# A change to a kernel

A Trainium2 kernel in Tile. Each change is traced through the code before it is run; then its result is given, and at the end why.

## The reference

~~~python
import numpy as np
import jax
import jax.numpy as jnp
def _softmax(x, axis=-1):
    return jax.nn.softmax(x, axis=axis)
def _gelu(x):
    return jax.nn.gelu(x, approximate=True)
def _silu(x):
    return jax.nn.silu(x)
def _sigmoid(x):
    return jax.nn.sigmoid(x)
def _layernorm(x, axis=-1, eps=1e-05):
    m = jnp.mean(x, axis=axis, keepdims=True)
    v = jnp.var(x, axis=axis, keepdims=True)
    return (x - m) / jnp.sqrt(v + eps)
def _scatter_add(tgt, idx, src, axis=0):
    return tgt.at[idx].add(src)
def _segment_sum(src, seg, n):
    return jax.ops.segment_sum(src, seg, n)
kernel_name = 'mk_cond_seq_d2_seqx_r4_95e627'
def setup_inputs(seed: int=0):
    np.random.seed(seed)
    _w = jnp.asarray
    def _rec_inputs():
        import jax
        import jax.numpy as jnp
        _rk = jax.random.key(seed)
        x = 1.648e-05 + 1 * jax.random.normal(jax.random.fold_in(_rk, 1), (4, 512, 288), jnp.float32)
        _lenS = 512 - jax.random.randint(jax.random.fold_in(_rk, 7), (4,), 0, max(1, 512 // 4) + 1, jnp.int32)
        _lenS2 = 512 - jax.random.randint(jax.random.fold_in(_rk, 8), (4,), 0, max(1, 512 // 4) + 1, jnp.int32)
        cond_1152 = 0.00914911 + 1.00357 * jax.random.normal(jax.random.fold_in(_rk, 11), (4, 288), jnp.float32)
        return (x, cond_1152)
    x, cond_1152 = _rec_inputs()
    def _L0_cond_setup():
        import jax, jax.numpy as jnp
        import numpy as np
        NUM_HEADS = 16
        NUM_EXPERTS = 4
        TOP_K = 2
        LN_EPS = 1e-06
        def _ln(h):
            mu = jnp.mean(h, axis=-1, keepdims=True)
            var = jnp.var(h, axis=-1, keepdims=True)
            return (h - mu) * jax.lax.rsqrt(var + LN_EPS)
        def _modulate(h, shift, scale):
            return h * (1.0 + scale[:, None, :]) + shift[:, None, :]
        key = jax.random.key(seed)
        ks = jax.random.split(key, 12)
        B, N, C = (8, 256, 288)
        H = 4 * C
        E = NUM_EXPERTS
        s = 0.02
        return {'x': jax.random.normal(ks[0], (B, N, C), jnp.float32), 'c': jax.random.normal(ks[1], (B, C), jnp.float32), 'w_adaln': jax.random.normal(ks[2], (C, 6 * C), jnp.float32) * s, 'b_adaln': jnp.zeros((6 * C,), jnp.float32), 'w_qkv': jax.random.normal(ks[3], (C, 3 * C), jnp.float32) * s, 'b_qkv': jnp.zeros((3 * C,), jnp.float32), 'w_proj': jax.random.normal(ks[4], (C, C), jnp.float32) * s, 'b_proj': jnp.zeros((C,), jnp.float32), 'w_gate': jax.random.normal(ks[5], (C, E), jnp.float32) * s, 'w1': jax.random.normal(ks[6], (E, C, H), jnp.float32) * s, 'b1': jnp.zeros((E, H), jnp.float32), 'w2': jax.random.normal(ks[7], (E, H, C), jnp.float32) * s, 'b2': jnp.zeros((E, C), jnp.float32)}
    _L0_cond_all = _L0_cond_setup()
    _L0_cond_in = {k: v for k, v in _L0_cond_all.items() if k in ('w_adaln', 'b_adaln', 'w_qkv', 'b_qkv', 'w_proj', 'b_proj', 'w_gate', 'w1', 'b1', 'w2', 'b2')}
    del _L0_cond_all
    def _L1_cond_setup():
        import jax, jax.numpy as jnp
        import numpy as np
        from jax.scipy.linalg import expm
        N, D, COND_DIM = (288, 64, 288)
        B, T = (16, 256)
        def _rotation(cond, W, b):
            v = jax.nn.silu(cond) @ W.T + b
            iu, ju = jnp.triu_indices(D, k=1)
            A = jnp.zeros((cond.shape[0], D, D), dtype=v.dtype)
            A = A.at[:, iu, ju].set(v).at[:, ju, iu].set(-v)
            return expm(A)
        key = jax.random.key(seed)
        k1, k2, k3, k4, k5 = jax.random.split(key, 5)
        x = jax.random.normal(k1, (B, T, N), dtype=jnp.float32)
        cond = jax.random.normal(k2, (B, COND_DIM), dtype=jnp.float32)
        P = jax.random.normal(k3, (N, D), dtype=jnp.float32)
        n_skew = D * (D - 1) // 2
        bound = 1.0 / np.sqrt(COND_DIM)
        W = jax.random.uniform(k4, (n_skew, COND_DIM), minval=-bound, maxval=bound, dtype=jnp.float32)
        b = jax.random.uniform(k5, (n_skew,), minval=-bound, maxval=bound, dtype=jnp.float32)
        return {'x': x, 'cond': cond, 'P': P, 'W': W, 'b': b}
    _L1_cond_all = _L1_cond_setup()
    _L1_cond_in = {k: v for k, v in _L1_cond_all.items() if k in ('P', 'W', 'b')}
    del _L1_cond_all
    return {'x': x, 'cond_1152': cond_1152, 'L0_cond_w_adaln': _L0_cond_in['w_adaln'], 'L0_cond_b_adaln': _L0_cond_in['b_adaln'], 'L0_cond_w_qkv': _L0_cond_in['w_qkv'], 'L0_cond_b_qkv': _L0_cond_in['b_qkv'], 'L0_cond_w_proj': _L0_cond_in['w_proj'], 'L0_cond_b_proj': _L0_cond_in['b_proj'], 'L0_cond_w_gate': _L0_cond_in['w_gate'], 'L0_cond_w1': _L0_cond_in['w1'], 'L0_cond_b1': _L0_cond_in['b1'], 'L0_cond_w2': _L0_cond_in['w2'], 'L0_cond_b2': _L0_cond_in['b2'], 'L1_cond_P': _L1_cond_in['P'], 'L1_cond_W': _L1_cond_in['W'], 'L1_cond_b': _L1_cond_in['b']}
def reference(x, cond_1152, L0_cond_w_adaln, L0_cond_b_adaln, L0_cond_w_qkv, L0_cond_b_qkv, L0_cond_w_proj, L0_cond_b_proj, L0_cond_w_gate, L0_cond_w1, L0_cond_b1, L0_cond_w2, L0_cond_b2, L1_cond_P, L1_cond_W, L1_cond_b):
    import jax
    import jax.numpy as jnp
    def _L0_cond_ref(x, c, w_adaln, b_adaln, w_qkv, b_qkv, w_proj, b_proj, w_gate, w1, b1, w2, b2):
        import jax, jax.numpy as jnp
        import numpy as np
        NUM_HEADS = 16
        NUM_EXPERTS = 4
        TOP_K = 2
        LN_EPS = 1e-06
        def _ln(h):
            mu = jnp.mean(h, axis=-1, keepdims=True)
            var = jnp.var(h, axis=-1, keepdims=True)
            return (h - mu) * jax.lax.rsqrt(var + LN_EPS)
        def _modulate(h, shift, scale):
            return h * (1.0 + scale[:, None, :]) + shift[:, None, :]
        B, N, C = x.shape
        nh = NUM_HEADS
        hd = C // nh
        mod = jax.nn.silu(c) @ w_adaln + b_adaln
        sh_msa, sc_msa, g_msa, sh_mlp, sc_mlp, g_mlp = jnp.split(mod, 6, axis=-1)
        h = _modulate(_ln(x), sh_msa, sc_msa)
        qkv = (h @ w_qkv + b_qkv).reshape(B, N, 3, nh, hd).transpose(2, 0, 3, 1, 4)
        q, k, v = (qkv[0], qkv[1], qkv[2])
        attn = jax.nn.softmax(jnp.einsum('bhqd,bhkd->bhqk', q, k) * hd ** (-0.5), axis=-1)
        o = jnp.einsum('bhqk,bhkd->bhqd', attn, v).transpose(0, 2, 1, 3).reshape(B, N, C)
        o = o @ w_proj + b_proj
        x = x + g_msa[:, None, :] * o
        xn = _modulate(_ln(x), sh_mlp, sc_mlp)
        xf = xn.reshape(-1, C)
        gate_logits = xf @ w_gate
        topk_logits, topk_idx = jax.lax.top_k(gate_logits, TOP_K)
        gates = jax.nn.softmax(topk_logits, axis=-1)
        cw = jnp.sum(jax.nn.one_hot(topk_idx, NUM_EXPERTS, dtype=xf.dtype) * gates[..., None], axis=1)
        hmid = jax.nn.gelu(jnp.einsum('tc,ech->eth', xf, w1) + b1[:, None, :], approximate=True)
        eo = jnp.einsum('eth,ehc->etc', hmid, w2) + b2[:, None, :]
        moe = jnp.einsum('te,etc->tc', cw, eo).reshape(B, N, C)
        return x + g_mlp[:, None, :] * moe
    def _L1_cond_ref(x, cond, P, W, b):
        import jax, jax.numpy as jnp
        import numpy as np
        from jax.scipy.linalg import expm
        N, D, COND_DIM = (288, 64, 288)
        B, T = (16, 256)
        def _rotation(cond, W, b):
            v = jax.nn.silu(cond) @ W.T + b
            iu, ju = jnp.triu_indices(D, k=1)
            A = jnp.zeros((cond.shape[0], D, D), dtype=v.dtype)
            A = A.at[:, iu, ju].set(v).at[:, ju, iu].set(-v)
            return expm(A)
        U, _ = jnp.linalg.qr(P)
        R = _rotation(cond, W, b)
        z = jnp.einsum('btn,nd->btd', x, U)
        z_rot = jnp.einsum('btd,bde->bte', z, R)
        x_rot = x + jnp.einsum('btd,nd->btn', z_rot - z, U)
        return x_rot
    x = _L0_cond_ref(x, cond_1152, L0_cond_w_adaln, L0_cond_b_adaln, L0_cond_w_qkv, L0_cond_b_qkv, L0_cond_w_proj, L0_cond_b_proj, L0_cond_w_gate, L0_cond_w1, L0_cond_b1, L0_cond_w2, L0_cond_b2)
    x = _L1_cond_ref(x, cond_1152, L1_cond_P, L1_cond_W, L1_cond_b)
    return x
~~~

## The kernel

This version passes the check below. Parts that the changes do not touch are left out, as marked.

~~~python
import math
from contextlib import ExitStack
import concourse.bass as bass
import concourse.tile as tile
from concourse import mybir
from concourse.bass import ds, ts
from concourse.masks import make_identity
from concourse._compat import with_exitstack
F32 = mybir.dt.float32
I32 = mybir.dt.int32
AF = mybir.ActivationFunctionType
ALU = mybir.AluOpType
AX = mybir.AxisListType
PSUM = bass.MemoryType.PSUM
DRAM = bass.MemoryType.DRAM
P = 128
HD = 18
HQ = 32
# ... lines 19 to 22 left out
HALVES = 2
CAPS = (640, 576, 576, 512)
FIRST = (0, 640, 1216, 1792)
SLOTS = 2304
ROW = 288 + 2 * 4
# ... lines 28 to 65 left out
):
    nc = tc.nc
    B, N, C = x.shape
    CC = C // 3
    NK = 3
    NT = N // P
    TT = B * NT
    NG = w_qk.shape[2] // P
    NH = NG * 4
    E, _, H = w1.shape
    NF = H // P
# ... lines 77 to 79 left out
    const = ctx.enter_context(tc.tile_pool(name="const", bufs=1))
    big = ctx.enter_context(tc.tile_pool(name="big", bufs=1))
# ... lines 82 to 85 left out
    nc.gpsimd.affine_select(
# ... lines 87 to 90 left out
        base=-HD,
        pattern=[[-HQ, 4], [0, HQ]],
        channel_multiplier=1,
# ... lines 94 to 99 left out
    xs = big.tile([P, TT, C], F32, name="xs")
# ... lines 101 to 136 left out
    with tc.tile_pool(name="ada", bufs=1) as ada, tc.tile_pool(
# ... lines 138 to 183 left out
    with tc.tile_pool(name="skew", bufs=1, side="right") as skew, tc.tile_pool(
# ... lines 185 to 204 left out
        at = 0
# ... lines 206 to 217 left out
    with ExitStack() as s1:
# ... lines 219 to 221 left out
        small = s1.enter_context(tc.tile_pool(name="small", bufs=4))
# ... lines 223 to 417 left out
        def route(b):
# ... lines 419 to 448 left out
            m2, k2 = top(2)
# ... lines 450 to 464 left out
        NN = B * NG
# ... lines 466 to 488 left out
    with ExitStack() as s2:
        rot = s2.enter_context(tc.tile_pool(name="rot", bufs=1))
        rs2 = s2.enter_context(tc.tile_pool(name="rs2", bufs=2))
        hp = s2.enter_context(tc.tile_pool(name="hp", bufs=2))
        accp = s2.enter_context(tc.tile_pool(name="accp", bufs=1))
        fin = s2.enter_context(tc.tile_pool(name="fin", bufs=1))
        dram = s2.enter_context(tc.tile_pool(name="dram", bufs=1, space=DRAM))
# ... lines 496 to 515 left out
        half = rot.tile([D, 1], F32, name="half")
# ... lines 517 to 617 left out
        for k in range(SQUARINGS):
# ... lines 619 to 626 left out
            for i in range(2):
                nc.vector.copy_predicated(
                    XY[:, i],
                    need[:, k, :].bitcast(I32).unsqueeze(2).to_broadcast([D, B, D]),
# ... lines 631 to 653 left out
        acc = accp.tile([P, TT, C], F32, name="acc")
        for b in range(B):
# ... lines 656 to 658 left out
            cwT = fin.tile([E, N], F32, tag="cwT", name=f"cwT{b}")
# ... lines 660 to 664 left out
        def expert(e, b):
            w1s, w2s = weights[e], weights2[e]
            hm = hp.tile([P, NF, N], F32, tag="hm", name=f"hm{e}{b}")
            for f in range(NF):
# ... lines 669 to 677 left out
                nc.scalar.activation(
                    hm[:, f, :], ph, AF.Gelu_apprx_tanh, bias=b1s[:, e, f : f + 1]
                )
            for t in range(NT):
                po = ps_o.tile([P, C], F32, tag="o", name=f"pe{e}{b}{t}")
                for f in range(NF):
                    nc.tensor.matmul(
                        po,
                        hm[:, f, ts(t, P)],
# ... lines 687 to 699 left out
        def finish(b):
            for t in range(NT):
                i = b * NT + t
                nc.vector.tensor_mul(acc[:, i, :], acc[:, i, :], gates[:, 1, b, :])
                nc.vector.tensor_add(xs[:, i, :], xs[:, i, :], acc[:, i, :])
            xT = fin.tile([CC, NK, N], F32, tag="xT", name=f"xT{b}")
            for k in range(NK):
                pt = ps_f.tile([P, N], F32, tag="f", name=f"pxT{b}{k}")
                for t in range(NT):
                    nc.tensor.transpose(
                        pt[:CC, ts(t, P)], xs[:, b * NT + t, ds(k * CC, CC)], ident
# ... lines 711 to 721 left out
            zT = fin.tile([D, N], F32, tag="zT", name=f"zT{b}")
            nc.scalar.copy(zT, pz[:D, :])
            for t in range(NT):
                po = ps_o.tile([P, C], F32, tag="o", name=f"py{b}{t}")
                nc.tensor.matmul(po, zT[:, ts(t, P)], uT, start=True, stop=True)
                nc.vector.tensor_add(
                    xs[:, b * NT + t, :], po, xs[:, b * NT + t, :]
                )
            nc.sync.dma_start(
                out=out[b].rearrange("(t p) c -> p t c", p=P),
                in_=xs[:, b * NT : (b + 1) * NT, :],
# ... lines 733 to 766 left out
):
    nc = tc.nc
    B, N, C = x.shape
    CC = C // 3
    NK = 3
    NT = N // P
    TT = B * NT
    NG = w_qk.shape[2] // P
    NH = NG * 4
    E, _, H = w1.shape
    NF = H // P
# ... lines 778 to 791 left out
    const = ctx.enter_context(tc.tile_pool(name="const", bufs=1))
    big = ctx.enter_context(tc.tile_pool(name="big", bufs=1))
    ident = const.tile([P, P], F32, name="ident")
    make_identity(nc, ident)
    neghalf = const.tile([P, NT], F32, name="neghalf")
    nc.gpsimd.memset(neghalf, -0.5)
    xs = big.tile([P, TT, C], F32, name="xs")
# ... lines 799 to 801 left out
    UR = big.tile([CC, NK, B, D], F32, name="UR")
    stat = big.tile([P, 2, B * NG], F32, name="stat")
    norms = big.tile([P, BH + 1], F32, name="norms")
    XY = big.tile([2 * D, 2, BH, D], F32, name="XY")
    modT = big.tile([CC, 2, NK, B], F32, name="modT")
    gates = big.tile([P, 2, B, C], F32, name="gates")
    dram = ctx.enter_context(tc.tile_pool(name="dram", bufs=1, space=DRAM))
    slots = [dram.tile([SLOTS, ROW], F32, name=f"slots{h}") for h in range(HALVES)]
    chosen = [
        dram.tile([B * N // HALVES * 2, C], F32, name=f"chosen{h}")
        for h in range(HALVES)
    ]
    brow = [const.tile([P, E + 1], I32, name=f"brow{h}") for h in range(HALVES)]
    b1r = const.tile([P, HALVES, E, NF], F32, name="b1r")
    numbers, wxs = {}, []
    def expert_weights(i):
        w1s = wxs[0].tile([P, 2, H], F32, tag="w1s", name=f"w1s{i}")
        w1r = wxs[0].tile([P, NF // 2 + 1, P], F32, tag="w1r", name=f"w1r{i}")
# ... lines 820 to 827 left out
        w = w1[ds(numbers[i], 1)]
# ... lines 829 to 832 left out
        for g in range(4):
            part = blocks[:, g // 2 :: 2, :]
            nc.sync.dma_start(out=w1r[ts(g, HQ), : part.shape[1], :], in_=part)
        return w1s, w1r
    def expert_weights2(i):
        w2s = hp.tile([P, NF, C], F32, tag="w2s", name=f"w2s{i}", bufs=2)
        nc.sync.dma_start(
            out=w2s,
            in_=w2[ds(numbers[i], 1)].rearrange("o (f p) c -> p (o f) c", p=P),
# ... lines 842 to 852 left out
    small = ctx.enter_context(tc.tile_pool(name="small", bufs=4))
    rot = ctx.enter_context(tc.tile_pool(name="rot", bufs=1))
    rs2 = ctx.enter_context(tc.tile_pool(name="rs2", bufs=2))
    wp = rt.tile([P, NG, C], F32, name="wp")
    with ExitStack() as s1:
# ... lines 858 to 865 left out
        cs = const.tile([CC, NK, B], F32, name="cs")
        nc.sync.dma_start(out=cs, in_=cT)
        for t in range(NT):
            nc.sync.dma_start(out=xs[:, t, :], in_=x[0, ts(t, P), :])
# ... lines 870 to 873 left out
        row01 = const.tile([2 * HQ, C], F32, name="row01")
        nc.vector.memset(row01, 0.0)
        for i in range(2):
            nc.scalar.dma_start(
                out=row01[i * HQ : i * HQ + B, :],
                in_=b_adaln[ds(i * C, C)].partition_broadcast(B),
# ... lines 880 to 884 left out
        scp = const.tile([CC, NK, HQ], F32, name="scp")
# ... lines 886 to 888 left out
        warm = const.tile([1, 1], F32, name="warm")
# ... lines 890 to 921 left out
        def compact(item, copy):
            w = wqk[:CC, :, item, :].rearrange("p k (h d) -> p k h d", d=HD)
            for at, i, h, n in parts_of(item):
                heads = raws[int(h >= HS)].rearrange("p k t (h r) -> p k t h r", r=HQ)
                copy(w[:, :, ds(at, n), :], heads[:, :, i, ds(h - HS * (h >= HS), n), :HD])
            w = wqk[CC : CC + 1, 0, item, :].rearrange("o (h d) -> o h d", d=HD)
            b = braw.rearrange("o (c r t g) -> o t g c r", c=4, t=2, g=NG)
            for at, i, g, c, n in in_groups(item):
                copy(w[:, ds(at, n), :], b[:, i, g, ds(c, n), :HD])
# ... lines 931 to 937 left out
        bp = const.tile([P, C], F32, name="bp")
        wgT = const.tile([CC, NK, E], F32, name="wgT")
        b1s = const.tile([P, E, NF], F32, name="b1s")
        def late_loads():
# ... lines 942 to 944 left out
            for i in range(4):
                nc.sync.dma_start(
                    out=badr[i * HQ : i * HQ + B, :],
                    in_=b_adaln[ds((2 + i) * C, C)].partition_broadcast(B),
# ... lines 949 to 952 left out
            for b in range(1, B):
                nc.sync.dma_start(
                    out=xs[:, b * NT : (b + 1) * NT, :],
# ... lines 956 to 994 left out
        below = const.tile([P, P], F32, name="below")
        nc.gpsimd.memset(below, 1.0)
        nc.gpsimd.affine_select(
# ... lines 998 to 1001 left out
            base=0,
            pattern=[[1, P]],
            channel_multiplier=-1,
        )
        every = const.tile([P, P], F32, name="every")
        nc.gpsimd.memset(every, 1.0)
        behind = const.tile([D, D], F32, name="behind")
        nc.gpsimd.memset(behind, 1.0)
        nc.gpsimd.affine_select(
# ... lines 1011 to 1014 left out
            base=0,
            pattern=[[-1, D]],
            channel_multiplier=1,
        )
        nc.gpsimd.memset(norms, 0.0)
        nextslot = const.tile([P, HALVES, E], F32, name="nextslot")
        lastslot = const.tile([P, HALVES, E], F32, name="lastslot")
        bounds = const.tile([P, 2, E, E], F32, name="bounds")
        expert = const.tile([P, E, E], F32, name="expert")
        ranks = const.tile([P, E, E], F32, name="ranks")
        tie = const.tile([P, E], F32, name="tie")
        for e in range(E):
            nc.gpsimd.memset(bounds[:, 0, :, e : e + 1], float(FIRST[e]))
            nc.gpsimd.memset(bounds[:, 1, :, e : e + 1], float(FIRST[e] + CAPS[e]))
            nc.gpsimd.memset(expert[:, :, e : e + 1], float(e))
            nc.gpsimd.memset(ranks[:, e, :], float(e))
            nc.gpsimd.memset(tie[:, e : e + 1], float(E - 1 - e))
        token2i = const.tile([P, TT // HALVES], I32, name="token2i")
        nc.gpsimd.iota(
            token2i, pattern=[[2 * P, TT // HALVES]], base=0, channel_multiplier=2
        )
        token2 = const.tile([P, TT // HALVES], F32, name="token2")
        nc.gpsimd.tensor_copy(token2, token2i)
        rank = const.tile([P, NT, E], F32, name="rank")
        for e in range(E):
            nc.gpsimd.memset(rank[:, :, e : e + 1], float(E - e))
        empty = const.tile([P, ROW], F32, name="empty")
        nc.gpsimd.memset(empty[:, :C], 0.0)
        nc.gpsimd.memset(empty[:, C:], 1.0e6)
        def moments(b, which):
            st = small.tile([P, NT, 6], F32, tag="st", name=f"st{which}{b}")
            mv = small.tile([P, NT, 2], F32, tag="mv", name=f"mv{which}{b}")
            def of(t):
                nc.vector.bn_stats(st[:, t, :], xs[:, b * NT + t, :])
# ... lines 1049 to 1065 left out
        def normalized(b, which, mv, rs):
            xh = rt.tile([P, NT, C], F32, tag="xh", name=f"xh{which}{b}", bufs=2)
            for t in range(NT):
                if (b, which) != (0, 0):
                    nc.scalar.activation(
                        xh[:, t, :],
                        xs[:, b * NT + t, :],
# ... lines 1073 to 1077 left out
                nc.vector.tensor_scalar(
                    xh[:, t, :],
                    xs[:, b * NT + t, :],
# ... lines 1081 to 1086 left out
        def turned_of(b, which, xh, k):
            pt = bank([P, N], f"pt{which}{b}{k}")
            for t in range(NT):
                nc.tensor.transpose(
                    pt[:CC, ts(t, P)], xh[:, t, ds(k * CC, CC)], ident
# ... lines 1092 to 1096 left out
                pt[:CC, :],
                AF.Identity,
                bias=modT[:, 2 * which, k, b : b + 1],
                scale=modT[:, 2 * which + 1, k, b : b + 1],
            )
        def clear_slots():
            def clear(h, i):
                nc.gpsimd.dma_start(out=slots[h][ts(i, P), :], in_=empty)
            return [
                lambda h=h, i=i: clear(h, i)
                for h in range(HALVES)
                for i in range(SLOTS // P)
            ]
        wg = rt.tile([P, E, C], F32, name="wg")
        def gate_vectors():
            rows = small.tile([P, C], F32, tag="og", name="wgrows", bufs=2)[:E]
            wgd = dram.tile([E, C], F32, name="wgd")
            def turn():
                pw = bank([P, N], "pwg")
                for k in range(NK):
# ... lines 1117 to 1128 left out
        def other_modulation():
            rows = ada.tile([P, C], F32, name="modrows")
            mdr = dram.tile([4, B, C], F32, name="mdr")
# ... lines 1132 to 1160 left out
        def skew_matrices(between):
# ... lines 1162 to 1165 left out
            udr = dram.tile([D, B, D], F32, name="udr")
# ... lines 1167 to 1205 left out
            def stores(part):
                for at, (r, to, i, lo, n) in enumerate(runs[part::8]):
                    (nc.sync, nc.gpsimd)[at % 2].dma_start(
                        out=udr[r, :, ds(to, n)],
                        in_=row[i * HQ : i * HQ + B, ds(lo, n)],
# ... lines 1211 to 1233 left out
            return (
# ... lines 1235 to 1239 left out
                + [lambda part=part: stores(part) for part in range(8)]
# ... lines 1241 to 1244 left out
        def rotations():
# ... lines 1246 to 1259 left out
            def norm():
                for k in range(SQUARINGS_FAST):
                    nc.gpsimd.memset(bounds_of[:, k, :], THETA2 * 4.0**k)
                for h in range(2):
                    at = ts(h, D)
                    nc.vector.tensor_copy(
                        I2[at], ident[at, at].unsqueeze(1).to_broadcast([D, BH, D])
# ... lines 1267 to 1278 left out
            def levels():
# ... lines 1280 to 1286 left out
                nc.vector.tensor_tensor(
                    need,
                    norms[:, :BH].unsqueeze(1).to_broadcast([P, SQUARINGS_FAST, BH]),
# ... lines 1290 to 1360 left out
        def triangular():
# ... lines 1362 to 1365 left out
            NN = rot.tile([D, 2, D], F32, name="NN")
# ... lines 1367 to 1485 left out
            def half():
# ... lines 1487 to 1553 left out
        def project(b, part, queue=nc.gpsimd):
# ... lines 1555 to 1611 left out
            heads = range(part * HS, min(part * HS + HS, NH))
            return (
                [
                    Split(lambda i=i: lead(i), lambda led, i=i: product(led, i))
                    for i in range(2 if part < 2 else 1)
# ... lines 1617 to 1638 left out
        def gather(step):
# ... lines 1640 to 1644 left out
            for c in range(4):
                nc.tensor.matmul(
                    avs[n][ts(c, HQ), :],
                    vts[b % 2][:, t, ds((4 * g + c) * (HD + 1), HQ)],
# ... lines 1649 to 1652 left out
        def normalize(n):
# ... lines 1654 to 1656 left out
            rdr = dram.tile([4, N], F32, name=f"rdr{n}")
# ... lines 1658 to 1682 left out
        def residual(b):
            gb = small.tile([P, C], F32, tag="gb", name=f"gb{b}", bufs=2)
            nc.gpsimd.tensor_tensor(gb, gates[:, 0, b, :], bp, ALU.mult)
            for t in range(NT):
                xt = xs[:, b * NT + t, :]
# ... lines 1688 to 1693 left out
        def merge(b):
# ... lines 1695 to 1706 left out
            def tile_of(po, t):
# ... lines 1708 to 1711 left out
                xt = xs[:, b * NT + t, :]
# ... lines 1713 to 1719 left out
        def route(b):
            xr = rt.tile([P, NT, ROW], F32, tag="xr", name=f"xr{b}", bufs=B // HALVES)
# ... lines 1722 to 1739 left out
        scattered = [[] for _ in range(HALVES)]
# ... lines 1741 to 1743 left out
        def choose(b, xr):
            h, b1 = divmod(b, BH)
            tiles = ds(b1 * NT, NT)
            if b1 == 0:
                halves[h] = (
                    small.tile([P, 2, TH, E], F32, tag="kk", name=f"kk{h}", bufs=2),
                    small.tile([P, TH, 2, E], F32, tag="raw", name=f"raw{h}", bufs=2),
                    small.tile([P, TH, E], F32, tag="both", name=f"both{h}", bufs=2),
# ... lines 1752 to 1754 left out
            kk, raw, both, sums, xrs = halves[h]
            xrs.append(xr)
            k1, k2 = kk[:, 0, tiles, :], kk[:, 1, tiles, :]
# ... lines 1758 to 1771 left out
            def weights_of():
                def top(i, eq):
                    m = small.tile([P, NT], F32, tag=f"m{i}", name=f"m{i}{b}")
                    nc.vector.tensor_reduce(m, lg, AX.X, ALU.max)
                    nc.vector.tensor_tensor(
                        eq, lg, m.unsqueeze(2).to_broadcast([P, NT, E]), ALU.is_equal
# ... lines 1778 to 1781 left out
                    nc.vector.tensor_tensor(
                        eq, eq, first.unsqueeze(2).to_broadcast([P, NT, E]), ALU.is_equal
# ... lines 1784 to 1787 left out
                m2 = top(2, k2)
                g2 = small.tile([P, NT], F32, tag="g2", name=f"g2{b}")
                nc.vector.tensor_sub(g2, m2, m1)
                kept.append(g2)
            def ratio():
                nc.scalar.activation(kept[0], kept[0], AF.Exp)
            def choices():
                nc.vector.tensor_add(both[:, tiles, :], k1, k2)
                if b1 == 0:
                    nc.vector.memset(sums[:, 0, :], 0.0)
                for t in range(b1 * NT, (b1 + 1) * NT):
                    nc.vector.tensor_add(sums[:, t + 1, :], sums[:, t, :], both[:, t, :])
                nc.vector.tensor_tensor(
                    raw[:, tiles, 1, :],
                    k2,
                    token2[:, tiles].unsqueeze(2).to_broadcast([P, NT, E]),
                    ALU.add,
                )
            def gates_of():
                g2 = kept[0]
                g1 = small.tile([P, NT], F32, tag="g1", name=f"g1{b}")
                nc.vector.tensor_scalar_add(g1, g2, 1.0)
                nc.vector.reciprocal(g1, g1)
                nc.vector.tensor_mul(g2, g2, g1)
                kg = small.tile([P, NT, E], F32, tag="kg", name=f"kg{b}")
                cb = raw[:, tiles, 0, :]
                nc.vector.tensor_tensor(
                    cb, k1, g1.unsqueeze(2).to_broadcast([P, NT, E]), ALU.mult
                )
                nc.vector.tensor_tensor(
                    kg, k2, g2.unsqueeze(2).to_broadcast([P, NT, E]), ALU.mult
                )
                nc.vector.tensor_add(cb, cb, kg)
            def ranks_of():
                pc = bank([P, N], f"pc{h}")
                pn = pc[:, TH * E : (TH + 1) * E]
                nc.tensor.matmul(
                    pc[:, : TH * E],
                    below,
                    both.rearrange("p t e -> p (t e)"),
# ... lines 1828 to 1849 left out
                nc.vector.tensor_tensor(
                    more,
                    size.unsqueeze(1).to_broadcast([P, E, E]),
                    size.unsqueeze(2).to_broadcast([P, E, E]),
# ... lines 1854 to 1857 left out
                nc.vector.tensor_tensor(
                    has, ranks, size.unsqueeze(1).to_broadcast([P, E, E]), ALU.is_equal
# ... lines 1860 to 1863 left out
                for half in range(2):
                    part = ts(half, P // 2)
                    nc.vector.tensor_copy(
                        number[part, E : E + 1], number[part, half + 1 : half + 2]
# ... lines 1868 to 1870 left out
                nc.vector.tensor_tensor(
                    ends_,
                    bounds,
                    has.rearrange("p r e -> p e r").unsqueeze(1).to_broadcast([P, 2, E, E]),
# ... lines 1875 to 1881 left out
            def by_rank():
                has = kept[2]
                of = small.tile([P, TH * 2, E, E], F32, tag="of", name=f"of{h}", bufs=1)
                nc.vector.tensor_tensor(
                    of,
                    raw.rearrange("p t k e -> p (t k) e")
                    .unsqueeze(2)
                    .to_broadcast([P, TH * 2, E, E]),
                    has.unsqueeze(1).to_broadcast([P, TH * 2, E, E]),
                    ALU.mult,
                )
                for i, xr_ in enumerate(xrs):
                    nc.vector.tensor_reduce(
                        xr_[:, :, C:],
                        of[:, ds(i * NT * 2, NT * 2)].rearrange(
# ... lines 1897 to 1902 left out
                nc.vector.tensor_tensor(
                    bias,
                    b1s.rearrange("p e f -> p f e")
                    .unsqueeze(1)
                    .to_broadcast([P, E, NF, E]),
                    has.unsqueeze(2).to_broadcast([P, E, NF, E]),
# ... lines 1909 to 1911 left out
            def slots_of():
                pos, _, firsts = kept[1:]
                pos = pos[:, :TH, :]
                def all_(m):
                    return m.unsqueeze(1).to_broadcast([P, TH, E])
# ... lines 1917 to 1924 left out
                nc.vector.tensor_tensor(
                    over, kk, pos.unsqueeze(1).to_broadcast([P, 2, TH, E]), ALU.mult
# ... lines 1927 to 1929 left out
                where = small.tile([P, 2, TH], I32, tag="where", name=f"where{h}", bufs=2)
                nc.vector.tensor_copy(where, idx)
                def scatter(t, i):
                    made = nc.gpsimd.indirect_dma_start(
                        out=slots[h],
                        out_offset=bass.IndirectOffsetOnAxis(
                            ap=where[:, i, t : t + 1], axis=0
                        ),
                        in_=xrs[t // NT][:, t % NT, :],
                        in_offset=None,
                        bounds_check=SLOTS - 1,
                        oob_is_err=False,
# ... lines 1942 to 1970 left out
        NN = B * NG
# ... lines 1972 to 1992 left out
        ST = CAPS[0] // P
        NB = 2
        XROW = ROW - C + 3 * P
        TILES = (5, 5, 4, 4)
        LOADED = (0, CAPS[0], FIRST[2] + 64, FIRST[3])
        def load_slots(i, pool, tag, bufs, queue=nc.sync):
# ... lines 1999 to 2001 left out
            xg = pool.tile([P, ST, XROW], F32, tag=tag, name=f"xg{i}", bufs=bufs)
            rows = slots[h][ds(LOADED[r], n * P), :].rearrange("(t p) c -> p t c", p=P)
            made = [queue.dma_start(out=xg[:, :n, : 2 * P], in_=rows[:, :, : 2 * P])]
            for g in range(4):
                made.append(
                    queue.dma_start(
                        out=xg[:, :n, ds(2 * P + g * HQ, HQ)], in_=rows[:, :, 2 * P : C]
                    )
                )
            made.append(queue.dma_start(out=xg[:, :n, 3 * P :], in_=rows[:, :, C:]))
# ... lines 2012 to 2018 left out
                        ),
                        reason="rows of every scatter",
                    )
            return xg
        def take_slots(i, xg):
            h, r = divmod(i, E)
            n = TILES[r]
            weight = small.tile([P, ST], F32, tag="weight", name=f"weight{i}")
            place = small.tile([P, ST], I32, tag="place", name=f"place{i}")
            xgT = wxs[0].tile([P, NK, CAPS[0]], F32, tag="xgT", name=f"xgT{i}")
            taken[i] = (weight, place, xgT)
            if r == 1:
                shared[h] = (
                    wxs[0].tile([P, NK, 64], F32, tag="xgS", name=f"xgS{h}"),
                    wxs[0].tile([P, NF, 64], F32, tag="hmS", name=f"hmS{h}"),
                )
            def ends():
                for to, at in ((weight, 3 * P), (place, 3 * P + E)):
                    if r == 1:
                        nc.scalar.copy(to[:, : n - 1], xg[:, : n - 1, at + r])
                        for half in range(2):
                            part = ts(half, P // 2)
                            nc.scalar.copy(
                                to[part, n - 1 : n], xg[part, n - 1, at + r + half : at + r + half + 1]
                            )
                    else:
                        nc.scalar.copy(to[:, :n], xg[:, :n, at + r])
                if r == 2:
                    nc.scalar.copy(xgT[:, :, :64], shared[h][0])
            def transpose(t):
                pt = bank([P, NK, P], f"pt{i}{t}")
                for k in range(NK):
                    nc.tensor.transpose(pt[:, k, :], xg[:, t, ts(k, P)], ident)
                nc.scalar.copy(xgT[:, :, ds(t * P + (64 if r == 2 else 0), P)], pt)
# ... lines 2053 to 2067 left out
        def prefetch():
            wxs.append(
                ctx.enter_context(tc.tile_pool(name="wx", bufs=1, side="right"))
# ... lines 2071 to 2080 left out
        PAIRS = NN * NT // 2
        HALF = NG * NT // 2
        plan = [{slot: [] for slot in "asb"} for _ in range(PAIRS)]
# ... lines 2084 to 2107 left out
        for b in range(B):
# ... lines 2109 to 2139 left out
            for g in range(NG):
                n = NG * b + g
                also_at = at + 2 * g + 2
                if also_at < PAIRS:
# ... lines 2144 to 2171 left out
        for pair in range(PAIRS):
# ... lines 2173 to 2187 left out
            if pair + 1 < PAIRS - HALF + 2:
# ... lines 2189 to 2194 left out
            for _ in range({0: 2, 1: 3, 2: 4}.get(pair - (PAIRS - HALF), 5)):
# ... lines 2196 to 2200 left out
    with ExitStack() as s2:
# ... lines 2202 to 2208 left out
        hp = s2.enter_context(tc.tile_pool(name="hp", bufs=2))
        fin = s2.enter_context(tc.tile_pool(name="fin", bufs=1))
        weights2 = [expert_weights2(0)]
        def second_bias(i, at):
            b2s = hp.tile([P, C], F32, tag="b2s", name=f"b2s{i}{at}", bufs=2)
            nc.gpsimd.indirect_dma_start(
                out=b2s,
                out_offset=None,
                in_=b2,
                in_offset=bass.IndirectOffsetOnAxis(
                    ap=brow[i // E][:, at : at + 1], axis=0
                ),
                bounds_check=E - 1,
                oob_is_err=False,
# ... lines 2223 to 2239 left out
        def hidden(i):
# ... lines 2241 to 2244 left out
            hm = hp.tile([P, NF, CAPS[0]], F32, tag="hm", name=f"hm{i}", bufs=1)
            for f0 in range(0, NF, 2):
# ... lines 2247 to 2271 left out
                for m, ph in enumerate(phs):
                    f = f0 + m
                    nc.scalar.activation(
                        hm[:, f, : CAPS[r]].rearrange("p (j s) -> p j s", j=NB),
# ... lines 2276 to 2280 left out
            hms[i] = hm
            if r == 1:
                nc.gpsimd.tensor_copy(shared[h][1], hm[:, :, 4 * P : CAPS[1]])
        def outputs(i):
            h, r = divmod(i, E)
            hm, w2s = hms[i], weights2[i]
            weight, place, _ = taken[i]
            b2s = second[i][0]
            tiles = [
                (t, weight, place, b2s, [(hm[:, :, ds(t * P + (64 if r == 2 else 0), P)], w2s)])
                for t in range(5 if r == 0 else 4)
            ]
            if r == 2:
                was = taken[i - 1]
                tiles.append(
                    (
# ... lines 2297 to 2300 left out
                        [(shared[h][1], weights2[i - 1]), (hm[:, :, :64], w2s)],
                    )
                )
            for t, weight, place, b2s, parts in tiles:
                po = bank_pair(f"pe{i}{t}")[:, 0, :C]
                rows = P // len(parts)
                for f in range(NF):
                    for m, (slots_, w) in enumerate(parts):
# ... lines 2309 to 2315 left out
                g = weight[:, t : t + 1]
                gb2 = hp.tile([P, C], F32, tag="gb2", name=f"gb2{i}{t}")
                nc.scalar.activation(gb2, b2s, AF.Copy, scale=g)
                y = hp.tile([P, C], F32, tag="y", name=f"y{i}{t}", bufs=3)
                if i + 1 == HALVES * E:
                    nc.vector.scalar_tensor_tensor(y, po, g, gb2, ALU.mult, ALU.add)
                else:
                    nc.scalar.activation(y, po, AF.Copy, scale=g)
                    nc.gpsimd.tensor_tensor(y, y, gb2, ALU.add)
                nc.gpsimd.indirect_dma_start(
                    out=chosen[h],
                    out_offset=bass.IndirectOffsetOnAxis(
                        ap=place[:, t : t + 1], axis=0
                    ),
                    in_=y,
# ... lines 2331 to 2336 stand in the diff
            PAIRS = TT // HALVES // 2
            st = {}
            late = []
            @staticmethod
            def load(i):
                h, r = divmod(i, Finish.PAIRS)
                if h:
                    if not r:
                        Finish.late.append(
                            hp.tile([P, Finish.PAIRS, 2, 2, C], F32, tag="hm", name="ycl", bufs=1)
                        )
                    yc = Finish.late[0][:, r]
                else:
                    yc = fin.tile([P, 2, 2, C], F32, tag="yc", name=f"yc{i}", bufs=2)
                for j, n in ((0, 1), (1, 1)) if i == Finish.PAIRS else ((0, 2),):
                    nc.sync.dma_start(
                        out=yc[:, ds(j, n)],
                        in_=chosen[h][ds((2 * r + j) * 2 * P, n * 2 * P), :].rearrange(
                            "(t p j) c -> p t j c", p=P, j=2
                        ),
                    )
                Finish.st[i] = yc
            @staticmethod
            def add(i):
                yc = Finish.st[i]
                for j, n in ((0, 1), (1, 1)) if i == Finish.PAIRS else ((0, 2),):
                    m, xi = yc[:, ds(j, n), 0, :], xs[:, ds(2 * i + j, n), :]
                    both = nc.gpsimd if i > Finish.PAIRS else nc.vector
                    both.tensor_tensor(m, m, yc[:, ds(j, n), 1, :], ALU.add)
                    g = gates[:, 1, 2 * i // NT, :].unsqueeze(1).to_broadcast([P, n, C])
                    nc.vector.tensor_mul(m, m, g)
                    nc.vector.tensor_add(xi, xi, m)
            @staticmethod
            def turn(i):
                xT = fin.tile([CC, NK, 2, P], F32, tag="xT", name=f"xT{i}", bufs=2)
                for j in range(2):
                    pt = bank([P, NK, P], f"pxT{i}{j}")
                    for k in range(NK):
                        nc.tensor.transpose(
                            pt[:CC, k, :], xs[:, 2 * i + j, ds(k * CC, CC)], ident
                        )
                    nc.scalar.copy(xT[:, :, j, :], pt[:CC])
                Finish.st[i] = xT
            @staticmethod
            def project_(i):
                pz = bank([P, P], f"pz{i}")
                for k in range(NK):
                    for j in range(2):
                        nc.tensor.matmul(
                            pz[ts(j, D), :],
                            UR[:, k, 2 * i // NT, :],
                            Finish.st[i][:, k, j, :],
# ... lines 2389 to 2391 left out
                zT = fin.tile([P, P], F32, tag="zT", name=f"zT{i}", bufs=2)
                nc.scalar.copy(zT, pz)
                Finish.st[i] = zT
            @staticmethod
            def store(i):
                py = bank_pair(f"py{i}")
                for j in range(2):
                    nc.tensor.matmul(
                        py[:, j, :C],
                        Finish.st[i][ts(j, D), :],
# ... lines 2402 to 2405 left out
                xi = xs[:, ts(i, 2), :]
                nc.vector.tensor_add(xi, py[:, :, :C], xi)
                b, t = divmod(2 * i, NT)
                nc.sync.dma_start(
                    out=out[b, ds(t * P, 2 * P), :].rearrange("(t p) c -> p t c", p=P),
                    in_=xi,
                )
        def all_fit():
            fit = fin.tile([P, 2, B * NG], F32, name="fit")
            for i, limit in enumerate((1.0e30, 1.0e20)):
                nc.vector.tensor_scalar(fit[:, i, :], stat[:, i, :], limit, None, ALU.is_lt)
            fits = fin.tile([P, 3], F32, name="fits")
# ... lines 2418 to 2420 left out
            room = fin.tile([P, HALVES, E], F32, name="room")
# ... lines 2422 to 2430 left out
            small_ = fin.tile([P, BH + 1], F32, name="small_")
# ... lines 2432 to 2441 left out
            nc.vector.tensor_scalar(
                flag,
                pf[:1, :1],
                float(P * (2 * B * NG + HALVES * E + BH + 1)) - 0.5,
# ... lines 2446 to 2449 left out
        PAIRS = Finish.PAIRS
        def early(n):
            if n < PAIRS:
                Finish.load(n)
            if n:
                Finish.add(n - 1)
# ... lines 2456 to 2481 left out
        earlies = [lambda n=n: early(n) for n in range(PAIRS + 1)]
        ends = [both_(*x) for x in zip(basis, earlies)] + basis[len(earlies) :]
        ends += [None, all_fit, subspace] + [None] * 4
        steps = HALVES * (E * NF + SLOTS // P)
        rest += [None] * (steps - len(rest) - len(ends)) + ends
        for i in range(HALVES * E):
            r = i % E
            second[i] = [second_bias(i, at) for at in ((r, E) if r == 2 else (r,))]
            for m, _ in enumerate(hidden(i)):
                if m == 1 and i + 1 < HALVES * E:
                    xg = load_slots(i + 1, hp, "xg", 1)
# ... lines 2493 to 2495 left out
            if i + 1 < HALVES * E:
                weights.append(expert_weights(i + 1))
                take, *takes = take_slots(i + 1, xg)
                take()
            for m, _ in enumerate(outputs(i)):
                if i + 1 < HALVES * E:
# ... lines 2502 to 2507 left out
            if i + 1 < HALVES * E:
# ... lines 2509 to 2512 left out
        for i in range(PAIRS, 2 * PAIRS):
            Finish.load(i)
        for n in range(2 * PAIRS + 2):
            if n > 1:
                Finish.store(n - 2)
            if PAIRS <= n + 2 < 2 * PAIRS:
                Finish.add(n + 2)
            if 0 < n <= 2 * PAIRS:
                Finish.project_(n - 1)
            if n < 2 * PAIRS:
                Finish.turn(n)
def kernel_body(tc, *args):
    nc = tc.nc
    with tc.tile_pool(name="flagp", bufs=1) as flagp:
        flag = flagp.tile([1, 1], I32, name="flag")
# ... lines 2528 to 2551 left out
    C = 288
# ... lines 2553 to 2600 left out
~~~

## The check

Each version is built for the chip and then run in the instruction-level simulator with its race detector on. The run must end, and the outputs must be finite and agree with the reference within bounds. A version can fail by a data race, a semaphore race, a deadlock, NaN or inf, wrong values, a read of memory that it has not written, or a refusal by the build. The simulator fills memory that was never written with NaN and refuses most reads of bytes that still belong to an earlier tile. Tile gives a tile its slot at its first write; tiles of one tag take their slots in the order in which the code first writes them, while other ready work may be reordered; a deadlock over slots is found when the kernel is built. The race detector takes semaphore waits and drains, with what follows from them, as order. Queue order serves between TensorE's matmuls and transposes, except in the row-tile case below; on another engine it does not order a compute instruction's write after an earlier compute instruction's read, whatever the distance. It also counts as data races, when nothing orders them, two engines on one PSUM bank and 32-partition quadrant, reads included; two matmuls from different row tiles of one tiling mode into one bank and quadrant; and two Pool instructions in which different Q7 cores both read or both write the same 16 partitions, the cores being counted from each operand's start partition. A wait on an engine's compute instruction covers its earlier compute instructions. Most reads of SBUF or PSUM bytes last written under another tensor's name are refused, padding included.

## Change 1, to the kernel above

~~~diff
--- before.py
+++ after.py
@@ -2331,6 +2331,7 @@
                     in_offset=None,
                     bounds_check=B * N // HALVES * 2 - 1,
                     oob_is_err=False,
+                    compute_op=ALU.add,
                 )
                 yield
         class Finish:
~~~

### Trace

1. The diff has one hunk. In `outputs(i)`, the `nc.gpsimd.indirect_dma_start` that scatters `y` into `chosen[h]` gains `compute_op=ALU.add`. Buffers touched: `chosen[h]`, a DRAM tile `[B * N // HALVES * 2, C]`; `y` (tag "y", three slots); `place`. No tag, shape, bank or index changes.

2. Shapes: B=4, N=512, C=288, so each `chosen[h]` has 4*512//2*2 = 2048 rows of 288 fp32, or 1152 bytes a row. `bounds_check` is 2047. E=4 and HALVES=2, so `i` runs 0..7 with h = i // 4, and `chosen[0]` is served by i=0..3. Tiles per `i` are 5, 4, 5, 4 (r=2 appends a shared tile to its four), making 18 scatters a half, which matches SLOTS // P = 18.

3. Is the operand legal? An accumulating DMA must be issued from GpSimd, and this call is on `nc.gpsimd`. `y` and `chosen[h]` are both F32, so no cast is added. The Trainium skill describes an indirect scatter with accumulate-add as an existing form. No refusal follows from the printed lines.

4. Are destination rows repeated? `token2` holds an even number per token, 2*P per tile plus 2 per partition, and `raw[:, tiles, 1, :]` is `k2 + token2`. Thus token j of the half owns rows 2j and 2j+1: the first choice gives 2j, the second 2j+1. 1024 tokens give rows 0..2047, each named once over the half. Empty slots carry 1.0e6 from `nc.gpsimd.memset(empty[:, C:], 1.0e6)`, which exceeds 2047 and is dropped under `oob_is_err=False`. So no duplicate index arises within one DMA or between two.

5. Does accumulation race between scatters? The skill warns that an accumulate reads its destination and writes later, so overlapping bytes need a semaphore wait. By step 4 the rows of different scatters are disjoint. Any dependency tracking on the whole tile could only add order. No lost addition is shown here.

6. What does the add read? Before the change, the scatter wrote `y` over the row, and the old content did not matter. After it, the row becomes old + y, so the old content is an operand. Who writes it first?

7. Writers of `chosen`: the tiles are made by `dram.tile([B * N // HALVES * 2, C], F32, name=f"chosen{h}")`, with no initial store. `clear_slots` writes `slots[h][ts(i, P), :]` from `empty`, 18 DMAs a half, and never names `chosen`. The only printed writer is this scatter; the only printed reader is `Finish.load`. Some lines are left out, but the earlier code needed no clear, since step 4 covers every row.

8. First trip: i=0, t=0, h=0. `y = po*g + b2s*g` is finite for filled slots. `place[:, 0:1]` names up to 128 rows of `chosen[0]`, none written before. The destination holds the simulator's NaN fill, so NaN + y = NaN lands in those rows. Middle trip: i=2, t=4 (the shared tile) names still other rows, also never written. Last trip: i=7, t=3 into `chosen[1]`, the same. Every one of the 2048 rows of a half becomes NaN.

9. Does anything stop it from reaching `out`? `Finish.load(0)` brings `chosen[0][0:512]` into `yc`; `Finish.add` sums the two choices, multiplies by `gates`, and adds into `xs`. NaN survives each. `turn`, `project_` and `store` then send `xs` to `out`. `all_fit` uses `stat`, slot limits and norms in its printed lines, not `chosen`, so no printed line routes around it.

10. Class of failure: the cause is an add onto never-written DRAM. The access is a destination operand inside its own tile, with no earlier tile's bytes known to lie there, so the visible effect is NaN rather than a refused stale read. A refusal at that implicit read is the nearest alternative.

11. Forecast: races and build rules show no fault. The certain fault, on every schedule, is NaN from the first scatter of `outputs(0)`, carried through `Finish.add` into `out`; a report as a never-written read ranks second.

Verdict before the run: it produces NaN or inf (chance of passing: 5 in 100).

### Result

The version produced NaN or inf.

~~~text
NonfiniteError: chosen0_87 has 147456 nan elements, 100%
~~~

## Trying a fix

Steps 7 and 8 found this fault. The 147456 elements equal 512 rows of 288, the span that `Finish.load(0)` reads from `chosen0`. Zeros must precede every add, so `clear` also stores the zero columns of `empty` over 16 blocks of 128 rows per half.

~~~diff
--- before.py
+++ after.py
@@ -1103,4 +1103,6 @@
             def clear(h, i):
                 nc.gpsimd.dma_start(out=slots[h][ts(i, P), :], in_=empty)
+                if i < B * N // HALVES * 2 // P:
+                    nc.gpsimd.dma_start(out=chosen[h][ts(i, P), :], in_=empty[:, :C])
             return [
                 lambda h=h, i=i: clear(h, i)
~~~

Blocks 0 to 15 cover all 2048 rows of each half, so each scatter adds `y` to zero. Both tiles and `empty` already exist, so no SBUF space is added. The remaining risks are 32 more DMAs on the Pool queue and the order from plain stores to indirect adds, which should follow from tracking of `chosen[h]`. The same kind of order already serves `slots[h]`, so a pass is likely. Chance of passing: 84 in 100.

The patched version passed the check.

The pass confirms that zeros stored before the scatters remove the NaN; the patched version was not run on a chip. The patch cures the fault and keeps the added line, at the price of 32 more stores from `nc.gpsimd`. The order said to serve `slots[h]` rests partly on left-out lines.

## Why change 1 failed

The deciding rule is the Trainium skill's, on its page about DMA bandwidth and descriptors: an accumulating DMA reads its destination and writes it later, so that destination needs a defined value first. Before the change, the plain scatter took nothing from the old rows, and its writes were the first that the reader needed. The NaN fill is the simulator's. On a chip, not run, the add would take whatever the HBM held, so the sums would be wrong unless it held zeros, though not necessarily NaN.

The trace in hindsight. The forecast was right, and steps 6 to 8 decided it. The shape arithmetic recounts: 2048 rows, 18 scatters a half, 1024 tokens with two rows each. The result settles step 10's doubt between NaN and a refused read: the report is NaN. Step 11, "carried through `Finish.add` into `out`", goes beyond the run, which shows NaN at the buffer and not in `out`. Step 8's claim for all 2048 rows is shown for 512 of them. The row ownership in step 4 and the routing in step 9 rest partly on left-out lines. The patched version passed, so no second fault stood behind the first in this check.

To carry over. When a plain scatter or store becomes an accumulating DMA, find the write that initialises every destination row before the first add; a buffer that plain writes filled completely may have none.
